# Graph message passing, linear attention and a top-two mixture of experts

A Trainium2 kernel in raw Bass, and a series of changes to it. Each change is traced through the code, then its result is given.

The kernel runs as phases of raw engine streams: `rank` orders the edges by the 128-row tile of `src`, `mix` computes linear attention and the rows `z_d`, `graph` gathers and sums edge rows, and `route`, `experts` and `combine` run a top-two expert layer. The running node rows stay in SBUF as `acc3`, 49 tiles of 128 rows by 256 columns, and matmul results pass through PSUM banks. Most phases use `paired`, which alternates two buffers by `s.u` over an odd number of steps, so each engine handles one step while another works on the next. Within a block, order between engines comes from explicit semaphores: producers raise them with `then_inc`, consumers call `wait_ge`, and in the step loops the thresholds are computed from the step index. Much dependent work within one engine goes through a `Chain`, which counts instructions and waits for its own count.

## The inputs

The reference program's inputs, by name, type and shape:

~~~text
x: float32 [6250, 256]
src: int32 [100000]
dst: int32 [100000]
edge_weight: float32 [100000]
L0_gnn_W: float32 [256, 256]
L0_gnn_b: float32 [256]
L0_mix_Wq: float32 [256, 256]
L0_mix_Wkv: float32 [512, 256]
L0_mix_Wproj: float32 [256, 256]
L0_mix_bproj: float32 [256]
L0_ffn_Wg: float32 [8, 256]
L0_ffn_bg: float32 [8]
L0_ffn_W1: float32 [8, 1024, 256]
L0_ffn_b1: float32 [8, 1024]
L0_ffn_W2: float32 [8, 256, 1024]
L0_ffn_b2: float32 [8, 256]
~~~

## The kernel

This version passes the check below. Parts that the changes do not touch are left out, as marked.

~~~python
import numpy as np
import concourse.bass as bass
from concourse import mybir
from contextlib import ExitStack
F32, F16, I32, U32, U16 = (mybir.dt.float32, mybir.dt.float16, mybir.dt.int32, mybir.dt.uint32, mybir.dt.uint16)
ALU = mybir.AluOpType
ACT = mybir.ActivationFunctionType
AX = mybir.AxisListType
P = 128
N, D = 6250, 256
NT = -(-N // P)
TAIL = N - (NT - 1) * P
NP = NT * P
E = 100000
EF = E // P
EC = EF + 1
ER = E - EF * P
ETM = (E + NT * (P - 1)) // P
UG, HG, QG = 12, 6, 6
ET = -(-ETM // (2 * UG)) * 2 * UG
W = 3
US = 17
assert EC % (2 * US) == 0
NE, H, TOP = 8, 1024, 2
MT = (TOP * N + NE * (P - 1)) // P
HB = H // P
DH = D // P
HEAD = 32
EPS = 1e-5
DEN_MIN = 1e-6
MISC = 3924
CH = DH * NE * H // 1024
class Arena:
    def __init__(self, t, cols):
# ... lines 35 to 44 left out
def matrix(a, n, m):
    return a.rearrange("p (n m) -> p n m", n=n, m=m)
class Chain:
# ... lines 48 to 55 left out
    def add(self, ins):
        self.k += 1
        ins.then_inc(self.sem, 1)
    def sync(self):
        self.e.wait_ge(self.sem, self.n + self.k)
    def link(self, ins):
        self.add(ins)
        self.sync()
def build(nc, A, out, stage=9):
    ctx = ExitStack()
    with ctx:
        c = Core()
        c.sem = lambda name: ctx.enter_context(nc.semaphore(name))
        sb = lambda name, n, dt=F32: ctx.enter_context(nc.sbuf_tensor(name, [P, n], dt))
# ... lines 70 to 84 left out
        ps = ctx.enter_context(nc.psum_tensor("ps", [P, 8 * 512], F32))
# ... lines 86 to 92 left out
        dram = lambda name, shape, dt=F32: nc.dram_tensor(name, shape, dt).ap()
# ... lines 94 to 109 left out
def dump(nc, c, out, stage):
    s = c.sem("dump")
    with nc.Block() as block:
        @block.sync
        def _(e):
            if stage == 1:
                e.dma_start(out[0:512, :].rearrange("(p a) d -> p (a d)", p=P)[:, 0:782], c.pos[:, 0:782].bitcast(F32)).then_inc(s, 16)
                e.wait_ge(s, 16)
            else:
                e.dma_start(out[0:(NT - 1) * P, :].rearrange("(t p) d -> p t d", p=P), c.acc3[:, 0:NT - 1, :]).then_inc(s, 16)
                e.wait_ge(s, 16)
                e.dma_start(out[(NT - 1) * P:N, :], c.acc3[0:TAIL, NT - 1, :]).then_inc(s, 16)
                e.wait_ge(s, 32)
def rank(nc, c, A):
# ... lines 124 to 152 left out
    def choose(e, b, u):
        e.wait_ge(s_pre, b + 1)
        e.copy_predicated(place, onehot[:, b, :].bitcast(U16), c.wide[u + 1][:, 0:EC]).then_inc(s_pos, 1)
        e.wait_ge(s_pos, b + 1)
    def places(e, b, u, free):
# ... lines 158 to 166 left out
        def _(e):
            for t, a in inputs:
                e.dma_start(t[:, 0:EF], a[0:EF * P].rearrange("(p t) -> p t", p=P)).then_inc(s_load, 16)
            e.wait_ge(s_preset, 3)
            for t, a in inputs:
                e.dma_start(t[0:ER, EF:EC], a[EF * P:E].rearrange("(p t) -> p t", t=1)).then_inc(s_load, 16)
            e.wait_ge(s_blank, 2)
            e.dma_start(c.rec_d.rearrange("(p t) w -> p (t w)", p=P), blanks.rearrange("p t w -> p (t w)")).then_inc(s_out, 16)
            e.wait_ge(s_blkrow, 1)
            e.dma_start(c.blk_d, blk_row[0:1, :]).then_inc(s_out, 16)
            e.wait_ge(s_out, 32)
        @block.gpsimd
        def _(e):
            g = Chain(e, s_g)
            iota = lambda t, n: g.add(e.iota(t, pattern=[[1, n]], base=0, channel_multiplier=0,
                                             allow_small_or_imprecise_dtypes=True))
            select = lambda t, op, base, pattern, by: e.affine_select(
                out=t, in_=t, compare_op=op, fill=0.0, base=base, pattern=pattern, channel_multiplier=by).then_inc(s_k, 1)
            iota(number, 64)
            iota(tile_no, ET)
            iota(c.column, P)
            g.add(e.memset(pick1, 1.0))
            g.add(e.memset(c.ident, 1.0))
            g.add(e.memset(before_f, 1.0))
            g.add(e.memset(few, 1.0))
            g.add(e.memset(band, 0.0))
            g.sync()
            e.memset(band[:, P - 1:P], 1.0).then_inc(s_k, 1)
            select(pick1, ALU.is_equal, 0, [[-1, NT], [0, P]], 1)
            select(c.ident, ALU.is_equal, 0, [[-1, P]], 1)
            select(before_f, ALU.is_gt, 0, [[1, P]], -1)
            select(few, ALU.is_gt, NT - 1, [[0, 2]], -1)
            e.wait_ge(s_load, 96)
            e.tensor_copy(rec[:, :, 0], dst).then_inc(s_rec, 1)
            e.tensor_copy(rec[:, :, 2], wgt).then_inc(s_rec, 1)
# ... lines 202 to 253 left out
        def _(e):
            e.wait_ge(s_k, 8)
            for x, y in cols:
                e.matmul(counts[:, x:y], band[:, P:2 * P], band[:, P:P + y - x], start=True, stop=False)
            with e.Fori(0, NT // 7) as i:
                for u in range(7):
                    b = i * 7 + u
                    e.wait_ge(s_hot, b + 1)
                    for x, y in cols:
                        e.matmul(counts[:, x:y], band[:, bass.ds(P - 1 - b, P)], onehot[:, bass.ds(b, 1), x:y],
                                 start=False, stop=False)
            for x, y in cols:
                l = e.matmul(counts[:, x:y], band[:, P:2 * P], band[:, P:P + y - x], start=False, stop=True)
            l.then_inc(s_cnt, 1)
            e.wait_ge(s_til, 1)
            e.matmul(starts[:, 0:1], before_f, tiles_f[:, 0:1], start=True, stop=True).then_inc(s_sta, 1)
            e.wait_ge(s_end, 1)
            e.matmul(row[0:1, 0:512], few[:, 0:1], started[:, 0:512], start=True, stop=True)
            e.matmul(row[0:1, 512:ET], few[:, 0:1], started[:, 512:ET], start=True, stop=True).then_inc(s_row, 1)
            e.wait_ge(s_base, 1)
            places(e, 0, 0, False)
            places(e, 1, 1, False)
            with e.Fori(1, (NT - 1) // 2) as i:
                for u in range(2):
                    places(e, i * 2 + u, u, True)
            places(e, NT - 1, 0, True)
class Step:
# ... lines 281 to 287 left out
    def later(self, n):
        return Step(self.j + n // 2, self.u)
    def prev(self):
        return Step(self.j - 1 + self.u, 1 - self.u)
def paired(e, steps, body, chain=None, per=0):
    assert steps % 2
    body(Step(0, 0))
    body(Step(0, 1))
    with e.Fori(1, steps // 2) as j:
        if chain:
            chain.enter(j - 1, 2 * per)
        for u in range(2):
            body(Step(j, u))
    if chain:
        chain.leave(steps // 2 - 1)
    body(Step(steps // 2, 0, False))
# ... lines 304 to 320 left out
def mix(nc, c, A):
# ... lines 322 to 351 left out
    S = lambda name: c.sem("mix_" + name)
# ... lines 353 to 366 left out
    RAW = [("w1T", 0), ("w1T", 1), ("w2T", 0), ("w2T", 1)]
# ... lines 368 to 375 left out
    def norm(e, s):
        if not s.fresh:
            e.wait_ge(s_tr, s.i - 1)
        e.tensor_scalar(xn[s.u], c.acc3[:, bass.ds(s.i, 1), :], mean[:, bass.ds(s.i, 1)], rstd[:, bass.ds(s.i, 1)],
                        ALU.subtract, ALU.mult).then_inc(s_xn, 1)
    def features(e, s):
        if s.more:
            norm(e, s.next())
        e.wait_ge(s_qk, s.i + 1)
        e.tensor_scalar(low, qk_ps[s.u], 0.0, None, ALU.min).then_inc(s_low, 1)
        if not s.fresh:
            e.wait_ge(s_ctx, s.i - 1)
# ... lines 388 to 396 left out
    def xt_copy(e, s):
        e.wait_ge(s_tr, s.i + 1)
        if not s.fresh:
            e.wait_ge(s_vz, s.i - 1)
        e.copy(xT[s.u], matrix(tr_ps[s.u][:, 0:D], DH, P)).then_inc(s_xt, 1)
    def copies(e, s):
        if s.more:
            xt_copy(e, s.next())
        e.wait_ge(s_low, s.i + 1)
        if not s.zero:
            e.wait_ge(s_kf, s.i)
        e.activation(ex, low, ACT.Exp).then_inc(s_ex, 1)
        e.wait_ge(s_vz, s.i + 1)
        if not s.fresh:
            e.wait_ge(s_ctx, s.i - 1)
        if not s.more:
            for h in range(DH):
                e.copy(vo[s.u][:, h, P:P + 1], valid)
        e.copy(vo[s.u][:, :, 0:P], matrix(vz_ps[s.u][:, 0:D], DH, P)).then_inc(s_vo, 1)
        if not s.fresh:
            e.wait_ge(s_zs[s.u], 16 * s.j)
        e.copy(zo[s.u], vz_ps[s.u][:, D:2 * D]).then_inc(s_zo, 1)
    def turn(e, s):
        e.wait_ge(s_xn, s.i + 1)
        if not s.fresh:
            e.wait_ge(s_xt, s.i - 1)
# ... lines 423 to 457 left out
    def out_proj(e, s):
# ... lines 459 to 463 left out
        for h in range(DH):
            e.matmul(vz_ps[s.u][:, 0:D], aT[s.u][:, h, :], wp[:, h, :], start=h == 0, stop=False)
        e.matmul(vz_ps[s.u][:, 0:D], ones[0:2, :], bias[0:2, :], start=False, stop=True).then_inc(s_pj, 1)
    with nc.Block() as block:
        @block.sync
        def _(e):
            e.wait_ge(s_x0, 1)
            e.dma_start(c.acc3[:, 0:last, :], A["x"][0:last * P, :].rearrange("(t p) d -> p t d", p=P)).then_inc(s_x, 16)
            e.dma_start(c.acc3[0:TAIL, last, :], A["x"][last * P:N, :]).then_inc(s_x, 16)
            e.dma_start(wq, A["q_wT"]).then_inc(s_w, 16)
            e.dma_start(wk, A["kv_wT"][:, :, 0:D]).then_inc(s_w, 16)
# ... lines 475 to 483 left out
            e.dma_start(raw, flat["w1T"][:, 8192:16384]).then_inc(s_raw, 16)
            def store(s):
                e.wait_ge(s_zo, s.i + 1)
                e.dma_start(c.z_d[bass.ds(s.i * P, P), :], zo[s.u]).then_inc(s_zs[s.u], 16)
# ... lines 488 to 504 left out
        def _(e):
            g = Chain(e, s_g)
            g.add(e.memset(spare, 0.0))
            g.add(e.memset(valid, 1.0))
            g.sync()
            e.affine_select(out=valid, in_=valid, compare_op=ALU.is_gt, fill=0.0, base=TAIL,
                            pattern=[[0, 1]], channel_multiplier=-1).then_inc(s_k, 1)
            rec = matrix(c.rec[:, 0:EC * W], EC, W)
            def scatter(j, first, tail=False):
                for u in range(2):
                    if not first:
                        e.wait_ge(s_sc[u], 16 * US * j)
                    at = (j * 2 + u) * US
                    g.add(e.tensor_copy(to[u], c.pos[:, bass.ds(at, US)]))
                    g.add(e.tensor_copy(matrix(what[u], US, W), rec[:, bass.ds(at, US), :]))
                    carry(e, g, spare)
                    for n in range(US):
                        k = ER if tail and u == 1 and n == US - 1 else P
                        e.indirect_dma_start(out=c.rec_d, out_offset=bass.IndirectOffsetOnAxis(ap=to[u][0:k, n:n + 1], axis=0),
                                             in_=what[u][0:k, n * W:n * W + W], in_offset=None).then_inc(s_sc[u], 16)
            trips = EC // (2 * US)
            scatter(0, True)
            with e.Fori(1, trips - 1) as j:
                g.enter(j - 1, 6)
                scatter(j, False)
            g.leave(trips - 2)
            scatter(trips - 1, False, True)
            for u in range(2):
                e.wait_ge(s_sc[u], 16 * US * trips)
        @block.vector
        def _(e):
            v = Chain(e, s_v)
            e.memset(c.acc3[:, last, :], 0.0).then_inc(s_x0, 1)
            e.memset(zeros, 0.0).then_inc(s_ones, 1)
            e.memset(biases, 0.0).then_inc(s_b10, 1)
# ... lines 540 to 592 left out
            def low_part(layer, j, u):
                k = j * 2 + u
                e.wait_ge(s_hi, CH * layer + k + 1)
                e.scalar_tensor_tensor(out=pieces(layer, 1, k), in0=shaped(layer, part[u]), scalar=c.scale[:, layer:layer + 1],
                                       in1=pieces(layer, 0, k), op0=ALU.mult, op1=ALU.subtract).then_inc(s_lo, 1)
# ... lines 598 to 602 left out
        def _(e):
            e.wait_ge(s_var, 1)
            e.activation(std, var, ACT.Sqrt).then_inc(s_std, 1)
            xt_copy(e, Step(0, 0))
            e.wait_ge(s_k, 1)
            e.wait_ge(s_ones, 4)
            paired(e, NT, lambda s: copies(e, s))
            e.wait_ge(s_scale, 1)
            for layer in range(2):
                with e.Fori(0, CH // 2) as j:
                    for u in range(2):
                        k = j * 2 + u
                        e.wait_ge(s_part[u], 16 * (CH // 2 * layer + j + 1))
                        e.activation(pieces(layer, 0, k), shaped(layer, part[u]), ACT.Copy,
                                     scale=c.scale[:, layer:layer + 1]).then_inc(s_hi, 1)
        @block.tensor
        def _(e):
            e.wait_ge(s_w, 16 * 7)
            e.wait_ge(s_ones, 4)
            e.matmul(ctx_ps, zeros[:, 0:P], matrix(zeros[:, 0:DH * (P + 1)], DH, P + 1), start=True, stop=False)
            turn(e, Step(0, 0))
            paired(e, NT, lambda s: project(e, s))
            context_sum(e, Step(NT // 2, 0))
            e.matmul(ctx_ps, zeros[:, 0:P], matrix(zeros[:, 0:DH * (P + 1)], DH, P + 1), start=False, stop=True).then_inc(s_ctx, 1)
            e.wait_ge(s_bd, 1)
            e.wait_ge(s_zo, NT)
            attend(e, Step(0, 0))
            paired(e, NT, lambda s: out_proj(e, s))
            e.wait_ge(s_bmax, 1)
            e.transpose(c.bank[7][0:2, 0:P], most2, c.ident).then_inc(s_mt, 1)
            e.wait_ge(s_mr, 1)
            e.matmul(c.bank[7][:, 256:260], ones[0:2, :], both[0:2, :], start=True, stop=True).then_inc(s_mb, 1)
def graph(nc, c):
    misc = Arena(c.misc, MISC)
# ... lines 637 to 641 left out
    S = lambda name: c.sem("graph_" + name)
# ... lines 643 to 646 left out
    with nc.Block() as block:
        @block.sync
        def _(e):
            e.dma_start(c.rec[:, :], c.rec_d.rearrange("(p t) w -> p (t w)", p=P)).then_inc(s_rec, 16)
            e.dma_start(c.pos[0:1, :], c.blk_d).then_inc(s_blk, 16)
        def fetch(e, q, u):
            part = slice(u * UG, (u + 1) * UG) if isinstance(q, int) else bass.ds(q * UG, UG)
            e.copy(idx[u], rec[:, part, 0]).then_inc(s_idx, 1)
            e.copy(near[u], rec_f[:, part, 1:3]).then_inc(s_near, 1)
        @block.scalar
        def _(e):
            e.wait_ge(s_rec, 16)
            fetch(e, 0, 0)
            fetch(e, 1, 1)
            with e.Fori(1, turns // 2) as j:
                for u in range(2):
                    q = j * 2 + u
                    e.wait_ge(s_mm[UG - 1], q - 1)
                    fetch(e, q, u)
        def gather(e, g, q, u):
            for k in range(UG):
                if k % QG == 0:
                    if k == 0:
                        e.wait_ge(s_idx, q + 1)
                    if not (isinstance(q, int) and q == 0):
                        e.wait_ge(s_mm[k + QG - 1], q)
                    carry(e, g, spare)
                e.indirect_dma_start(out=rows[k], out_offset=None, in_=c.z_d,
                                     in_offset=bass.IndirectOffsetOnAxis(ap=idx[u][:, k:k + 1], axis=0)).then_inc(s_row[k], 16)
        @block.gpsimd
        def _(e):
            g = Chain(e, s_g)
            gather(e, g, 0, 0)
            gather(e, g, 1, 1)
            with e.Fori(1, turns // 2) as j:
                g.enter(j - 1, 2 * UG // QG)
                for u in range(2):
                    gather(e, g, j * 2 + u, u)
            g.leave(turns // 2 - 1)
# ... lines 686 to 689 left out
        def _(e):
            e.wait_ge(s_near, 1)
            e.wait_ge(s_blk, 16)
            for k in range(LEAD):
                one_hot(e, 0, k)
            def turn(q, u, more=True):
                _, starts = nc.values_load_multi_w_load_instructions(
                    c.pos[0:1, bass.ds(q * UG, UG)], engines=[mybir.EngineType.DVE], min_val=0, max_val=(NT - 1) * D)
                for k in range(UG):
                    n = k + LEAD
                    if n == UG and more:
                        e.wait_ge(s_near, q + 2)
                    if n < UG:
                        one_hot(e, u, n)
                    elif more:
                        one_hot(e, 1 - u, n - UG)
                    rows_of = c.acc[:, bass.ds(starts[k], D)]
                    e.wait_ge(s_mm[k], q + 1)
                    if k:
                        e.wait_ge(s_add[k - 1], q + 1)
                    elif not (isinstance(q, int) and q == 0):
                        e.wait_ge(s_add[UG - 1], q)
                    e.tensor_tensor(rows_of, rows_of, c.bank[k % HG][:, 0:D], ALU.add).then_inc(s_add[k], 1)
            turn(0, 0)
            turn(1, 1)
            with e.Fori(1, turns // 2 - 1) as j:
                turn(j * 2, 0)
                turn(j * 2 + 1, 1)
            turn(turns - 2, 0)
            turn(turns - 1, 1, False)
        @block.tensor
        def _(e):
            with e.Fori(0, turns) as q:
                for k in range(UG):
                    e.wait_ge(s_hot, q * UG + k + 1)
                    e.wait_ge(s_row[k], 16 * (q + 1))
                    e.matmul(c.bank[k % HG][:, 0:D], hot[k % HG], rows[k], start=True, stop=True).then_inc(s_mm[k], 1)
def route(nc, c, A):
    misc, more, pos = Arena(c.misc, MISC), Arena(c.rec, ET * W), Arena(c.pos, ET)
    more.t = c.rec[:, :].bitcast(F32)
    pos.t = c.pos[:, :].bitcast(F32)
    c.prob = [pos.take(NT) for _ in range(TOP)]
    c.slot = [pos.take(NT, I32) for _ in range(TOP)]
    c.experts = matrix(pos.take((MT + 1) * 2, I32), (MT + 1) // 2, 4)
    c.token = pos.take(MT, I32)
# ... lines 735 to 737 left out
    mean, var, std, rstd = (more.take(NT) for _ in range(4))
    scores = matrix(more.take(NT * NE), NT, NE)
    shared = more.at
    wg = matrix(more.take(DH * NE), DH, NE)
    bg, ones = more.take(NE), more.take(P)
    xn = [misc.take(D) for _ in range(2)]
    xT = [matrix(misc.take(D), DH, P) for _ in range(2)]
    tok = [misc.take(2 * D, F16) for _ in range(2)]
    S = lambda name: c.sem("route_" + name)
    s_w, s_v, s_var, s_std, s_ones, s_xn, s_tr, s_xt, s_gate, s_hi, s_lo = map(S, (
        "weights", "vector", "var", "std", "ones", "xn", "tr", "xt", "gate", "hi", "lo"))
    s_score = S("score")
    s_st = [S("store0"), S("store1")]
    def score(e, s):
        e.wait_ge(s_gate, s.i + 1)
        e.copy(scores[:, bass.ds(s.i, 1), :], g_ps[s.u][:, 0:NE].rearrange("p (a t) -> p a t", a=1)).then_inc(s_score, 1)
    tr_ps, g_ps, bg_ps = [c.bank[4], c.bank[5]], [c.bank[0], c.bank[1]], c.bank[2][:, 0:NE]
    def norm(e, s):
        if not s.fresh:
            e.wait_ge(s_tr, s.i - 1)
            e.wait_ge(s_lo, s.i - 1)
        e.tensor_scalar(xn[s.u], c.acc3[:, bass.ds(s.i, 1), :], mean[:, bass.ds(s.i, 1)], rstd[:, bass.ds(s.i, 1)],
                        ALU.subtract, ALU.mult).then_inc(s_xn, 1)
    def turn(e, s):
        e.wait_ge(s_xn, s.i + 1)
        if not s.fresh:
            e.wait_ge(s_xt, s.i - 1)
        for h in range(DH):
            l = e.transpose(tr_ps[s.u][:, h * P:h * P + P], xn[s.u][:, h * P:h * P + P], c.ident)
        l.then_inc(s_tr, 1)
    def gate(e, s):
        if s.more:
            turn(e, s.next())
        e.wait_ge(s_xt, s.i + 1)
        if not s.fresh:
            e.wait_ge(s_score, s.i - 1)
        for h in range(DH):
            l = e.matmul(g_ps[s.u][:, 0:NE], xT[s.u][:, h, :], wg[:, h, :], start=h == 0, stop=h == DH - 1)
        l.then_inc(s_gate, 1)
    with nc.Block() as block:
        @block.sync
        def _(e):
            e.dma_start(wg, A["gate_wT"]).then_inc(s_w, 16)
            e.dma_start(bg[0:1, :], A["gate_b"]).then_inc(s_w, 16)
            def store(s):
                e.wait_ge(s_lo, s.i + 1)
                e.dma_start(c.tok_d[bass.ds(s.i * P, P), :], tok[s.u]).then_inc(s_st[s.u], 16)
            paired(e, NT, store)
            e.wait_ge(s_st[0], 16 * (NT // 2 + 1))
            e.wait_ge(s_st[1], 16 * (NT // 2))
        @block.vector
        def _(e):
            v = Chain(e, s_v)
            e.memset(ones, 1.0).then_inc(s_ones, 1)
            stats(e, v, c, st, mean, var, s_var)
            e.wait_ge(s_std, 1)
            v.link(e.reciprocal(rstd, std))
            norm(e, Step(0, 0))
            def split(s):
                if s.more:
                    norm(e, s.next())
                e.wait_ge(s_hi, s.i + 1)
                e.tensor_tensor(tok[s.u][:, D:2 * D], xn[s.u], tok[s.u][:, 0:D], ALU.subtract).then_inc(s_lo, 1)
            paired(e, NT, split)
        @block.scalar
        def _(e):
            e.wait_ge(s_var, 1)
            e.activation(std, var, ACT.Sqrt).then_inc(s_std, 1)
            def copies(s):
                e.wait_ge(s_xn, s.i + 1)
                if not s.fresh:
                    e.wait_ge(s_st[s.u], 16 * s.j)
                e.copy(tok[s.u][:, 0:D], xn[s.u]).then_inc(s_hi, 1)
                e.wait_ge(s_tr, s.i + 1)
                if not s.fresh:
                    e.wait_ge(s_gate, s.i - 1)
                e.copy(xT[s.u], matrix(tr_ps[s.u][:, 0:D], DH, P)).then_inc(s_xt, 1)
                if not s.zero:
                    score(e, s.prev())
            paired(e, NT, copies)
            score(e, Step(NT // 2, 0))
        @block.tensor
        def _(e):
            e.wait_ge(s_w, 32)
            e.wait_ge(s_ones, 1)
            e.matmul(bg_ps, ones[0:1, :], bg[0:1, :], start=True, stop=True)
            turn(e, Step(0, 0))
            paired(e, NT, lambda s: gate(e, s))
    misc.at = 0
    more.at = shared
    share = c.share
    hot = [matrix(more.take(NT * NE), NT, NE) for _ in range(TOP)]
    mask16 = matrix(more.take(NE * NT, F16), NE, NT)
    ones16 = more.take(P, F16)
    slots, after = matrix(misc.take(NE * NT), NE, NT), matrix(misc.take(NE * NT), NE, NT)
    by_token = matrix(misc.take(NT * NE), NT, NE)
    ones_row = misc.take(NE * NT)
    slot_f = [misc.take(NT) for _ in range(TOP)]
    last_e, past, tiles, ends, shift = (misc.take(NE) for _ in range(5))
    tiles_i = misc.take(2 * NE, I32)
    begun = matrix(misc.take(MT * (NE - 1)), MT, NE - 1)
    order = misc.take(MT)
    gap, ex, total = (misc.take(NT) for _ in range(3))
    best = [misc.take(NT) for _ in range(TOP)]
    rank_of = more.take(NE)
    lead = more.take(NT)
    above, sums = matrix(c.bank[0][:, 0:NE * NT], NE, NT), matrix(c.bank[1][:, 0:NE * NT], NE, NT)
    flat = lambda a: a.rearrange("p a b -> p (a b)")
    turned = lambda a: a.rearrange("p a b -> p b a")
    col = lambda a: a.rearrange("p (t a) -> p t a", a=1)
    s_c, s_mask, s_cnt, s_gap, s_ex = map(S, ("chain2", "mask", "counts", "gap", "ex"))
    with nc.Block() as block:
        @block.vector
        def _(e):
            v = Chain(e, s_c)
            v.add(e.memset(ones16, 1.0))
            v.add(e.memset(ones_row, 1.0))
            v.add(e.memset(past, 0.0))
            v.link(e.tensor_scalar(rank_of, c.column[:, 0:NE], -1.0, float(NE), ALU.mult, ALU.add))
            wide = [P, NT, NE]
            v.link(e.tensor_tensor(scores, scores, bg_ps.rearrange("p (a e) -> p a e", a=1).to_broadcast(wide), ALU.add))
            for k in range(TOP):
                v.link(e.tensor_reduce(best[k], scores, AX.X, ALU.max))
                v.link(e.tensor_tensor(hot[k], scores, col(best[k]).to_broadcast(wide), ALU.is_equal))
                v.link(e.tensor_tensor(by_token, hot[k], rank_of.rearrange("p (a e) -> p a e", a=1).to_broadcast(wide), ALU.mult))
                v.link(e.tensor_reduce(lead, by_token, AX.X, ALU.max))
                v.link(e.tensor_tensor(hot[k], by_token, col(lead).to_broadcast(wide), ALU.is_equal))
                if k == 0:
                    v.link(e.scalar_tensor_tensor(out=scores, in0=hot[0], scalar=-3e38, in1=scores, op0=ALU.mult, op1=ALU.add))
            e.tensor_tensor(gap, best[1], best[0], ALU.subtract).then_inc(s_gap, 1)
            for k in range(TOP):
                v.add(e.tensor_scalar(hot[k][:, NT - 1, :], hot[k][:, NT - 1, :], c.valid, None, ALU.mult))
            v.sync()
            e.tensor_tensor(turned(mask16), hot[0], hot[1], ALU.add).then_inc(s_mask, 1)
            e.wait_ge(s_ex, 1)
            v.link(e.tensor_scalar(total, ex, 1.0, None, ALU.add))
            v.link(e.reciprocal(c.prob[0], total))
            v.link(e.tensor_tensor(c.prob[1], ex, c.prob[0], ALU.mult))
            v.add(e.tensor_tensor(share, hot[0], col(c.prob[0]).to_broadcast([P, NT, NE]), ALU.mult))
            v.link(e.tensor_tensor(by_token, hot[1], col(c.prob[1]).to_broadcast([P, NT, NE]), ALU.mult))
            v.link(e.tensor_tensor(share, share, by_token, ALU.add))
            e.wait_ge(s_cnt, 1)
# ... lines 880 to 882 left out
            v.add(e.tensor_tensor(slots, after, sums, ALU.subtract))
            v.link(e.tensor_tensor(tiles, last_e, past, ALU.subtract))
            v.link(e.tensor_tensor(slots, slots, above, ALU.add))
            v.link(e.tensor_scalar(tiles_i[:, 0:NE], tiles, P - 1.0, None, ALU.add))
            v.link(e.tensor_scalar(tiles_i[:, NE:2 * NE], tiles_i[:, 0:NE], 7, None, ALU.logical_shift_right))
            v.link(e.tensor_copy(tiles, tiles_i[:, NE:2 * NE]))
            v.link(e.tensor_tensor_scan(ends, ones_row[:, 0:NE], tiles, 0.0, ALU.mult, ALU.add))
            v.link(e.tensor_tensor(shift, ends, tiles, ALU.subtract))
            v.link(e.scalar_tensor_tensor(out=shift, in0=shift, scalar=float(P), in1=past, op0=ALU.mult, op1=ALU.subtract))
            v.link(e.tensor_tensor(slots, slots, col(shift).to_broadcast([P, NE, NT]), ALU.add))
            for k in range(TOP):
                v.link(e.tensor_tensor(by_token, hot[k], turned(slots), ALU.mult))
                v.link(e.tensor_reduce(slot_f[k], by_token, AX.X, ALU.add))
                v.link(e.tensor_copy(c.slot[k], slot_f[k]))
            v.link(e.tensor_tensor(begun, col(c.column[:, 0:MT]).to_broadcast([P, MT, NE - 1]),
                                   ends[:, 0:NE - 1].rearrange("p (a e) -> p a e", a=1).to_broadcast([P, MT, NE - 1]), ALU.is_ge))
            v.link(e.tensor_reduce(order, begun, AX.X, ALU.add))
# ... lines 900 to 904 left out
        def _(e):
            e.wait_ge(s_gap, 1)
            e.activation(ex, gap, ACT.Exp).then_inc(s_ex, 1)
        @block.tensor
        def _(e):
            e.wait_ge(s_mask, 1)
            e.wait_ge(s_c, 1)
            e.matmul(flat(above), c.before, flat(mask16), start=True, stop=True)
            e.matmul(flat(sums), ones16, flat(mask16), start=True, stop=True).then_inc(s_cnt, 1)
# ... lines 914 to 924 left out
    with nc.Block() as block:
        @block.gpsimd
        def _(e):
            for k in range(TOP):
                e.iota(number[k], pattern=[[TOP * P, NT]], base=k + 1, channel_multiplier=TOP,
                       allow_small_or_imprecise_dtypes=True).then_inc(s_n, 1)
            e.iota(nowhere, pattern=[[P, MT]], base=TOP * NP, channel_multiplier=1,
                   allow_small_or_imprecise_dtypes=True).then_inc(s_n, 1)
        @block.vector
        def _(e):
            v = Chain(e, s_c3)
            e.wait_ge(s_n, TOP + 1)
            for k in range(TOP):
                v.add(e.tensor_tensor(number[k][:, NT - 1:NT], number[k][:, NT - 1:NT], c.valid, ALU.mult))
# ... lines 939 to 941 left out
                v.link(e.tensor_copy(flat(tile_f[k]), part))
            def hots(g, first=False):
                some = lambda a: a[:, bass.ds(g, 1), :].rearrange("p a (t b) -> p (a t) b", b=1)
                for k in range(TOP):
# ... lines 946 to 949 left out
                    v.link(e.tensor_tensor(hot_tile[k], c.column[:, 0:MT].rearrange("p (a t) -> p a t", a=1).to_broadcast([P, 7, MT]),
                                           some(tile_f[k]).to_broadcast([P, 7, MT]), ALU.is_equal))
                    e.tensor_tensor(hot_tile[k], hot_tile[k], some(matrix(number[k], NT // 7, 7)).to_broadcast([P, 7, MT]), ALU.mult).then_inc(s_rows, 1)
            hots(0, True)
            with e.Fori(1, NT // 7) as g:
# ... lines 955 to 968 left out
        def _(e):
            def sums(g, start=False, stop=False):
                for k in range(TOP):
                    e.wait_ge(s_rows, g * TOP + k + 1)
                    for n in range(7):
                        l = e.matmul(who, hot_row[k][:, n, :], hot_tile[k][:, n, :], start=start and k == n == 0,
                                     stop=stop and k == TOP - 1 and n == 6)
                    l.then_inc(s_used[k], 1)
            sums(0, start=True)
            with e.Fori(1, NT // 7 - 1) as g:
                sums(g)
            sums(NT // 7 - 1, stop=True)
def experts(nc, c, A):
# ... lines 982 to 992 left out
    S = lambda name: c.sem("experts_" + name)
# ... lines 994 to 998 left out
    AHEAD = 4
# ... lines 1000 to 1005 left out
    BEHIND = ((), (), (0,), (1,), (2,), (3, 4), (5,), (6, 7))
# ... lines 1007 to 1047 left out
    def result(e, s):
# ... lines 1049 to 1051 left out
        e.activation(y2[s.u], y_ps[s.u][:, D:2 * D], ACT.Copy, scale=c.descale[:, 1:2]).then_inc(s_y2, 1)
    def total(e, s):
        e.wait_ge(s_y2, s.i + 1)
        e.scalar_tensor_tensor(out=y[s.u], in0=y_ps[s.u][:, 0:D], scalar=c.descale[:, 1:2], in1=y2[s.u],
                               op0=ALU.mult, op1=ALU.add).then_inc(s_y, 1)
    with nc.Block() as block:
        @block.sync
        def _(e):
            e.wait_ge(s_b0, 1)
            e.dma_start(bias_f[0:NE, :], A["b1"]).then_inc(s_b, 16)
            e.dma_start(bias_f[32:32 + NE, :], A["b1"]).then_inc(s_b, 16)
        @block.gpsimd
        def _(e):
# ... lines 1065 to 1093 left out
            for i in range(MT - AHEAD, MT):
                scatter(Step(i // 2, i % 2))
            e.wait_ge(s_ys[0], 16 * (MT // 2 + 1))
            e.wait_ge(s_ys[1], 16 * (MT // 2))
        @block.scalar
        def _(e):
            e.wait_ge(s_b, 32)
            e.wait_ge(s_b0, 2)
            e.activation(bias[0:NE, :], bias_f[0:NE, :], ACT.Copy, scale=c.scale[0:NE, 0:1]).then_inc(s_bh, 1)
            e.activation(bias[32:32 + NE, :], bias_f[32:32 + NE, :], ACT.Copy, scale=c.scale[32:32 + NE, 0:1]).then_inc(s_bh, 1)
            def step(s):
                e.wait_ge(s_tr, s.i + 1)
                if not s.fresh:
                    e.wait_ge(s_h, 2 * s.i - 2)
                e.copy(xT[s.u], tr_ps[s.u]).then_inc(s_xt, 1)
                if not s.zero:
                    relu(e, s.prev())
                    if not s.first2:
                        result(e, s.prev().prev())
            paired(e, MT, step)
            relu(e, Step(MT // 2, 0))
            result(e, Step(MT // 2 - 1, 1))
            result(e, Step(MT // 2, 0))
        @block.vector
        def _(e):
            e.memset(bias_f, 0.0).then_inc(s_b0, 1)
            e.memset(bias, 0.0).then_inc(s_b0, 1)
            e.wait_ge(s_bh, 2)
            e.scalar_tensor_tensor(out=bias[32:32 + NE, :], in0=bias_f[32:32 + NE, :], scalar=c.scale[32:32 + NE, 0:1],
                                   in1=bias[32:32 + NE, :], op0=ALU.mult, op1=ALU.subtract).then_inc(s_bias, 1)
            def rest(s):
                for n in range(2):
                    e.wait_ge(s_high, 2 * s.i + 1 + n)
                    if not s.fresh and n == 0:
                        e.wait_ge(s_out, s.i - 1)
                    part = slice(n * half, (n + 1) * half)
                    e.scalar_tensor_tensor(out=low[s.u][:, part, :], in0=h_ps[s.u][:, part, :], scalar=0.0,
                                           in1=high[s.u][:, part, :], op0=ALU.max, op1=ALU.subtract).then_inc(s_low, 1)
                if not s.zero:
                    total(e, s.prev())
            paired(e, MT, rest)
            total(e, Step(MT // 2, 0))
        @block.tensor
        def _(e):
            e.wait_ge(s_bias, 1)
            e.wait_ge(s_sel, 3)
            turn(e, Step(0, 0))
            known = {}
            def step(s):
                if s.u == 0:
                    _, x = nc.values_load_multi_w_load_instructions(
                        c.experts[0:1, bass.ds(s.j, 1), 0:3], engines=[mybir.EngineType.PE], min_val=0, max_val=NE - 1)
                    known[-1], known[0], known[1] = x
                if s.more:
                    turn(e, s.next())
                for m in range(HB):
                    first(e, s, known[s.u], m)
                    if not s.zero:
                        for n in BEHIND[m]:
                            second(e, s.prev(), known[s.u - 1], n)
            paired(e, MT, step)
            for m in range(HB):
                second(e, Step(MT // 2, 0), known[0], m)
def combine(nc, c, A, out):
    G = 7
    steps = NT // G
    big, misc = Arena(c.big, 4 * 8192), Arena(c.misc, MISC)
    ys = [big.take(G * TOP * D).rearrange("p (t k d) -> p t k d", t=G, k=TOP) for _ in range(2)]
    b2 = matrix(big.take(G * D), G, D)
    cb = [misc.take(P) for _ in range(2)]
    cbT = [misc.take(P) for _ in range(2)]
    pairs = -(-G // 2)
    S = lambda name: c.sem("combine_" + name)
    s_b2, s_z, s_cb, s_ct, s_cbT, s_b, s_v, s_o, s_st = map(S, (
        "b2", "zero", "cb", "ct", "cbT", "b", "vector", "o", "store"))
    s_y = [S("y0"), S("y1")]
    b_ps = [matrix(c.bank[m], 2, D) for m in range(pairs)]
    ct_ps = [c.bank[pairs], c.bank[pairs + 1]]
    tiles = lambda s, n, k: bass.ds(s.i * G + n, k)
    with nc.Block() as block:
        @block.sync
        def _(e):
            def load(s):
                if not s.fresh:
                    e.wait_ge(s_o, pairs * (s.i - 1))
                full = G if s.more else G - 1
                for n, size, to in ((s.i * G * P, full * P, ys[s.u][:, 0:full]), (N - TAIL, TAIL, ys[s.u][0:TAIL, G - 1:G])):
                    if size:
                        e.dma_start(to.rearrange("p t k d -> p t (k d)"),
                                    c.y_d[bass.ds(TOP * n, TOP * size), :].rearrange(
                                        "(t p k) d -> p t (k d)", p=min(P, size), k=TOP)).then_inc(s_y[s.u], 16)
                    if s.more:
                        break
            paired(e, steps, load)
        @block.scalar
        def _(e):
            def shares(s):
                if not s.fresh:
                    e.wait_ge(s_ct, s.i - 1)
                e.copy(matrix(cb[s.u][:, 0:G * NE], G, NE), c.share[:, tiles(s, 0, G), :]).then_inc(s_cb, 1)
                if not s.fresh:
                    e.wait_ge(s_b, pairs * (s.i - 1))
                e.wait_ge(s_ct, s.i + 1)
                e.copy(cbT[s.u], ct_ps[s.u][:, 0:P]).then_inc(s_cbT, 1)
            e.wait_ge(s_z, 3)
            for t in range(G):
                e.dma_start(b2[t * NE:t * NE + NE, t, :], A["b2"]).then_inc(s_b2, 16)
            paired(e, steps, shares)
        @block.gpsimd
        def _(e):
            with e.Fori(0, steps - 1) as i:
                e.wait_ge(s_o, pairs * (i + 1))
                e.dma_start(out[bass.ds(i * (G * P), G * P), :].rearrange("(t p) d -> p t d", p=P),
                            c.acc3[:, bass.ds(i * G, G), :]).then_inc(s_st, 16)
            e.wait_ge(s_o, pairs * steps)
            e.dma_start(out[N - TAIL - (G - 1) * P:N - TAIL, :].rearrange("(t p) d -> p t d", p=P),
                        c.acc3[:, NT - G:NT - 1, :]).then_inc(s_st, 16)
            e.dma_start(out[N - TAIL:N, :], c.acc3[0:TAIL, NT - 1, :]).then_inc(s_st, 16)
            e.wait_ge(s_st, 16 * (steps + 1))
        @block.vector
        def _(e):
            v = Chain(e, s_v)
            for t in (cb[0], cb[1], b2):
                e.memset(t, 0.0).then_inc(s_z, 1)
            def add(s):
                e.wait_ge(s_y[s.u], 16 * (s.j + (1 if s.more else 2)))
                for k in range(TOP):
                    for n in range(G):
                        t = tiles(s, n, 1)
                        a = c.acc3[:, t, :]
                        l = e.scalar_tensor_tensor(out=a, in0=ys[s.u][:, n:n + 1, k, :], scalar=c.prob[k][:, t], in1=a,
                                                   op0=ALU.mult, op1=ALU.add)
                        v.add(l)
                    v.sync()
                for m in range(pairs):
                    e.wait_ge(s_b, pairs * s.i + m + 1)
                    k = min(2, G - 2 * m)
                    a = c.acc3[:, tiles(s, 2 * m, k), :]
                    e.tensor_tensor(a, b_ps[m][:, 0:k, :], a, ALU.add).then_inc(s_o, 1)
            paired(e, steps, add, v, TOP * G)
        @block.tensor
        def _(e):
            e.wait_ge(s_b2, 16 * G)
            def bias(s):
                e.wait_ge(s_cb, s.i + 1)
                if not s.fresh:
                    e.wait_ge(s_cbT, s.i - 1)
                e.transpose(ct_ps[s.u][:, 0:P], cb[s.u], c.ident).then_inc(s_ct, 1)
                e.wait_ge(s_cbT, s.i + 1)
                for n in range(G):
                    if n % 2 == 0 and not s.zero:
                        e.wait_ge(s_o, pairs * (s.i - 1) + n // 2 + 1)
                    l = e.matmul(b_ps[n // 2][:, n % 2, :], cbT[s.u], b2[:, n, :], start=True, stop=True)
                    if n % 2 or n == G - 1:
                        l.then_inc(s_b, 1)
            paired(e, steps, bias)
_INS = ["x", "src", "dst", "edge_weight", "gnn_wT", "gnn_b", "q_wT", "kv_wT", "proj_wT", "proj_b",
        "gate_wT", "gate_b", "w1T", "b1", "w2T", "b2"]
def kernel(**inputs):
    import numpy as _np
    import concourse.bacc as _bacc
    from concourse import mybir as _mybir
    from concourse.bass_utils import run_bass_kernel_spmd as _run
    a = {k.replace("L0_", ""): _np.asarray(v) for k, v in inputs.items()}
    rows = lambda w: w.reshape(DH, P, -1).transpose(1, 0, 2)
    lay = {"x": a["x"], "src": a["src"], "dst": a["dst"], "edge_weight": a["edge_weight"],
           "gnn_wT": rows(a["gnn_W"].T), "gnn_b": a["gnn_b"].reshape(1, D),
# ... lines 1261 to 1265 left out
           "w2T": a["ffn_W2"].transpose(2, 0, 1).reshape(HB, P, NE * D).transpose(1, 0, 2),
           "b2": a["ffn_b2"]}
    nc = _bacc.Bacc("TRN2", target_bir_lowering=False, num_devices=1)
    arrays, args = {}, {}
    for name in _INS:
        arrays["in_" + name] = _np.ascontiguousarray(lay[name])
        args[name] = nc.dram_tensor("in_" + name, lay[name].shape, _mybir.dt.from_np(lay[name].dtype),
                                    kind="ExternalInput").ap()
    out = nc.dram_tensor("out0", (N, D), F32, kind="ExternalOutput").ap()
    build(nc, args, out, STAGE)
    return _run(nc, [arrays], core_ids=[0]).results[0]["out0"]
STAGE = 4
~~~

## The check

Each version is built for the chip and then run in the instruction-level simulator with its race detector on. The run must end, and the outputs must be finite and agree with the reference within bounds. A version can fail by a data race (a PSUM bank conflict among them), a semaphore race, a deadlock, NaN or inf, wrong values, a read of memory that it has not written, or a refusal by the build. The simulator fills memory that was never written with NaN and refuses most reads of bytes that still belong to an earlier tile.

## Change 1, to the kernel above

~~~diff
--- before.py
+++ after.py
@@ -16,7 +16,7 @@
 EC = EF + 1
 ER = E - EF * P
 ETM = (E + NT * (P - 1)) // P
-UG, HG, QG = 12, 6, 6
+UG, HG, QG = 12, 6, 4
 ET = -(-ETM // (2 * UG)) * 2 * UG
 W = 3
 US = 17
@@ -751,7 +751,7 @@
     def score(e, s):
         e.wait_ge(s_gate, s.i + 1)
         e.copy(scores[:, bass.ds(s.i, 1), :], g_ps[s.u][:, 0:NE].rearrange("p (a t) -> p a t", a=1)).then_inc(s_score, 1)
-    tr_ps, g_ps, bg_ps = [c.bank[4], c.bank[5]], [c.bank[0], c.bank[1]], c.bank[2][:, 0:NE]
+    tr_ps, g_ps = [c.bank[4], c.bank[5]], [c.bank[0], c.bank[1]]
     def norm(e, s):
         if not s.fresh:
             e.wait_ge(s_tr, s.i - 1)
@@ -772,8 +772,8 @@
         if not s.fresh:
             e.wait_ge(s_score, s.i - 1)
         for h in range(DH):
-            l = e.matmul(g_ps[s.u][:, 0:NE], xT[s.u][:, h, :], wg[:, h, :], start=h == 0, stop=h == DH - 1)
-        l.then_inc(s_gate, 1)
+            e.matmul(g_ps[s.u][:, 0:NE], xT[s.u][:, h, :], wg[:, h, :], start=h == 0, stop=False)
+        e.matmul(g_ps[s.u][:, 0:NE], ones[0:1, :], bg[0:1, :], start=False, stop=True).then_inc(s_gate, 1)
     with nc.Block() as block:
         @block.sync
         def _(e):
@@ -804,14 +804,13 @@
             e.wait_ge(s_var, 1)
             e.activation(std, var, ACT.Sqrt).then_inc(s_std, 1)
             def copies(s):
-                e.wait_ge(s_xn, s.i + 1)
-                if not s.fresh:
-                    e.wait_ge(s_st[s.u], 16 * s.j)
-                e.copy(tok[s.u][:, 0:D], xn[s.u]).then_inc(s_hi, 1)
                 e.wait_ge(s_tr, s.i + 1)
                 if not s.fresh:
                     e.wait_ge(s_gate, s.i - 1)
                 e.copy(xT[s.u], matrix(tr_ps[s.u][:, 0:D], DH, P)).then_inc(s_xt, 1)
+                if not s.fresh:
+                    e.wait_ge(s_st[s.u], 16 * s.j)
+                e.copy(tok[s.u][:, 0:D], xn[s.u]).then_inc(s_hi, 1)
                 if not s.zero:
                     score(e, s.prev())
             paired(e, NT, copies)
@@ -820,7 +819,6 @@
         def _(e):
             e.wait_ge(s_w, 32)
             e.wait_ge(s_ones, 1)
-            e.matmul(bg_ps, ones[0:1, :], bg[0:1, :], start=True, stop=True)
             turn(e, Step(0, 0))
             paired(e, NT, lambda s: gate(e, s))
     misc.at = 0
@@ -855,7 +853,6 @@
             v.add(e.memset(past, 0.0))
             v.link(e.tensor_scalar(rank_of, c.column[:, 0:NE], -1.0, float(NE), ALU.mult, ALU.add))
             wide = [P, NT, NE]
-            v.link(e.tensor_tensor(scores, scores, bg_ps.rearrange("p (a e) -> p a e", a=1).to_broadcast(wide), ALU.add))
             for k in range(TOP):
                 v.link(e.tensor_reduce(best[k], scores, AX.X, ALU.max))
                 v.link(e.tensor_tensor(hot[k], scores, col(best[k]).to_broadcast(wide), ALU.is_equal))
@@ -1129,9 +1126,10 @@
                     part = slice(n * half, (n + 1) * half)
                     e.scalar_tensor_tensor(out=low[s.u][:, part, :], in0=h_ps[s.u][:, part, :], scalar=0.0,
                                            in1=high[s.u][:, part, :], op0=ALU.max, op1=ALU.subtract).then_inc(s_low, 1)
-                if not s.zero:
-                    total(e, s.prev())
+                if not s.zero and not s.first2:
+                    total(e, s.prev().prev())
             paired(e, MT, rest)
+            total(e, Step(MT // 2 - 1, 1))
             total(e, Step(MT // 2, 0))
         @block.tensor
         def _(e):
@@ -1164,8 +1162,8 @@
     cbT = [misc.take(P) for _ in range(2)]
     pairs = -(-G // 2)
     S = lambda name: c.sem("combine_" + name)
-    s_b2, s_z, s_cb, s_ct, s_cbT, s_b, s_v, s_o, s_st = map(S, (
-        "b2", "zero", "cb", "ct", "cbT", "b", "vector", "o", "store"))
+    s_b2, s_z, s_cb, s_ct, s_cbT, s_b, s_v, s_read, s_o, s_st = map(S, (
+        "b2", "zero", "cb", "ct", "cbT", "b", "vector", "read", "o", "store"))
     s_y = [S("y0"), S("y1")]
     b_ps = [matrix(c.bank[m], 2, D) for m in range(pairs)]
     ct_ps = [c.bank[pairs], c.bank[pairs + 1]]
@@ -1202,10 +1200,10 @@
         @block.gpsimd
         def _(e):
             with e.Fori(0, steps - 1) as i:
-                e.wait_ge(s_o, pairs * (i + 1))
+                e.wait_ge(s_o, i + 1)
                 e.dma_start(out[bass.ds(i * (G * P), G * P), :].rearrange("(t p) d -> p t d", p=P),
                             c.acc3[:, bass.ds(i * G, G), :]).then_inc(s_st, 16)
-            e.wait_ge(s_o, pairs * steps)
+            e.wait_ge(s_o, steps)
             e.dma_start(out[N - TAIL - (G - 1) * P:N - TAIL, :].rearrange("(t p) d -> p t d", p=P),
                         c.acc3[:, NT - G:NT - 1, :]).then_inc(s_st, 16)
             e.dma_start(out[N - TAIL:N, :], c.acc3[0:TAIL, NT - 1, :]).then_inc(s_st, 16)
@@ -1216,6 +1214,12 @@
             for t in (cb[0], cb[1], b2):
                 e.memset(t, 0.0).then_inc(s_z, 1)
             def add(s):
+                for m in range(pairs):
+                    e.wait_ge(s_b, pairs * s.i + m + 1)
+                    k = min(2, G - 2 * m)
+                    a = c.acc3[:, tiles(s, 2 * m, k), :]
+                    l = e.tensor_tensor(a, b_ps[m][:, 0:k, :], a, ALU.add).then_inc(s_read, 1)
+                e.wait_ge(s_read, pairs * s.i + pairs)
                 e.wait_ge(s_y[s.u], 16 * (s.j + (1 if s.more else 2)))
                 for k in range(TOP):
                     for n in range(G):
@@ -1223,14 +1227,13 @@
                         a = c.acc3[:, t, :]
                         l = e.scalar_tensor_tensor(out=a, in0=ys[s.u][:, n:n + 1, k, :], scalar=c.prob[k][:, t], in1=a,
                                                    op0=ALU.mult, op1=ALU.add)
-                        v.add(l)
-                    v.sync()
-                for m in range(pairs):
-                    e.wait_ge(s_b, pairs * s.i + m + 1)
-                    k = min(2, G - 2 * m)
-                    a = c.acc3[:, tiles(s, 2 * m, k), :]
-                    e.tensor_tensor(a, b_ps[m][:, 0:k, :], a, ALU.add).then_inc(s_o, 1)
-            paired(e, steps, add, v, TOP * G)
+                        if k < TOP - 1:
+                            v.add(l)
+                        elif n == G - 1:
+                            l.then_inc(s_o, 1)
+                    if k < TOP - 1:
+                        v.sync()
+            paired(e, steps, add, v, G)
         @block.tensor
         def _(e):
             e.wait_ge(s_b2, 16 * G)
@@ -1242,7 +1245,7 @@
                 e.wait_ge(s_cbT, s.i + 1)
                 for n in range(G):
                     if n % 2 == 0 and not s.zero:
-                        e.wait_ge(s_o, pairs * (s.i - 1) + n // 2 + 1)
+                        e.wait_ge(s_read, pairs * (s.i - 1) + n // 2 + 1)
                     l = e.matmul(b_ps[n // 2][:, n % 2, :], cbT[s.u], b2[:, n, :], start=True, stop=True)
                     if n % 2 or n == G - 1:
                         l.then_inc(s_b, 1)
~~~

This change sets `QG` to 4, moves the gate bias into the `g_ps` accumulation, reorders `copies` in `route`, defers `total` by one step, and in `combine` adds `b_ps` first, with `s_read` and one `s_o` increment per step. Two things are to be checked: whether `bias` overwrites `b_ps` only after `add` has read it, and whether every `s_o` wait, `load`'s included, matches the increments `add` makes.

In `bias`, the matmuls of pair `n // 2` wait for `s_read` at `pairs * (s.i - 1) + n // 2 + 1`. `add` raises `s_read` once per pair, on the `tensor_tensor` that reads `b_ps[m]`. With `pairs` at 4, that count is reached by pair `m` of the step before, so `b_ps` is overwritten only after it has been read.

`add` now raises `s_o` once per step, on the `scalar_tensor_tensor` with `k` 1 and `n` 6. The stores wait for `i + 1` and for `steps`, which fits. `load` still has `e.wait_ge(s_o, pairs * (s.i - 1))`.

For steps 0 and 1 that threshold is not above 0, so both loads go out and `add` completes both steps, leaving `s_o` at 2. For step 2 the sync engine waits for 4. The vector engine, in step 2, waits for `s_y[0]` at 16 * (1 + 1) = 32, where 16 stands. The step 2 load is the next to add to it, and only `add` in steps 2 and 3 could lift `s_o` to 4. Neither engine moves.

Verdict: it deadlocks.

Result: the version deadlocked.

~~~text
DeadlockException: Deadlock detected!
simulate(): machine quiescent with 14 timeline(s) still parked — deadlock:
  Core 0: DVE waits for SP, SP waits for DVE.
  The program has branches, so an instruction said to be still to come may never run.
  Core 0: DVE is stuck at I-7894 (FusedRegOps, just before kernel.py:1228): combine_y0 (Sem254) is 16 and must be >= 32. SP I-6680 (DMACopy, kernel.py:1180) would add 16, but comes 1 instruction after I-7881, where SP is stuck; 2 more instructions would add to it.
  Core 0: SP is stuck at I-7881 (FusedRegOps, just before kernel.py:1180): combine_o (Sem252) is 2 and must be >= 4. DVE I-7025 (TensorScalarPtr, kernel.py:1228) would add 1, but comes 28 instructions after I-7894, where DVE is stuck; 2 more instructions would add to it.
[cut]
~~~

## Change 2, to the kernel above

~~~diff
--- before.py
+++ after.py
@@ -804,14 +804,13 @@
             e.wait_ge(s_var, 1)
             e.activation(std, var, ACT.Sqrt).then_inc(s_std, 1)
             def copies(s):
-                e.wait_ge(s_xn, s.i + 1)
-                if not s.fresh:
-                    e.wait_ge(s_st[s.u], 16 * s.j)
-                e.copy(tok[s.u][:, 0:D], xn[s.u]).then_inc(s_hi, 1)
                 e.wait_ge(s_tr, s.i + 1)
                 if not s.fresh:
                     e.wait_ge(s_gate, s.i - 1)
                 e.copy(xT[s.u], matrix(tr_ps[s.u][:, 0:D], DH, P)).then_inc(s_xt, 1)
+                if not s.fresh:
+                    e.wait_ge(s_st[s.u], 16 * s.j)
+                e.copy(tok[s.u][:, 0:D], xn[s.u]).then_inc(s_hi, 1)
                 if not s.zero:
                     score(e, s.prev())
             paired(e, NT, copies)
~~~

In `route`, this change makes the scalar engine's `copies` fill `xT` before `tok`, and drops its explicit wait on `s_xn`. Two things are to be checked: whether `s_tr` reaching `s.i + 1` implies that `norm` has finished writing `xn[s.u]` before the `tok` copy reads it, and whether the new order of the waits on `s_tr`, `s_gate` and `s_st` leaves no cycle among the engines.

`norm` raises `s_xn` on the instruction that writes `xn[s.u]`. `turn` executes `e.wait_ge(s_xn, s.i + 1)` before its transposes of `xn[s.u]`, and the last of these raises `s_tr`. A count of `s.i + 1` on `s_tr` therefore stands behind the same count on `s_xn`, and the `tok` copy reads finished data. The next `norm` on that buffer waits for `s_lo`, whose subtraction in `split` waited for `s_hi` from this copy.

For step i, `copies` first needs `s_tr` at i + 1. That `turn` needs `s_xt` at i - 1 and `norm` for i, which needs `s_lo` at i - 1; `copies` of step i - 2 feeds both. `s_gate` at i - 1 also rests on `s_xt` at i - 1. `s_st[s.u]` at `16 * s.j` counts the earlier stores of that buffer, the newest behind `s_lo` of step i - 2. `score` for step i - 1 needs `s_gate` at i, whose `gate` needs `s_xt` at i, raised in step i - 1, and `s_score` at i - 2, raised in step i - 2. Each wait leads back to an earlier step of `copies`, so no cycle forms.

Verdict: it passes the check.

Result: the version passed the check.

## Change 3, to the kernel above

~~~diff
--- before.py
+++ after.py
@@ -16,7 +16,7 @@
 EC = EF + 1
 ER = E - EF * P
 ETM = (E + NT * (P - 1)) // P
-UG, HG, QG = 12, 6, 6
+UG, HG, QG = 12, 6, 4
 ET = -(-ETM // (2 * UG)) * 2 * UG
 W = 3
 US = 17
~~~

This change sets `QG` from 6 to 4, so `gather` waits and calls `carry` once for every four row fetches instead of every six. Two things are to be checked: whether the wait on `s_mm[k + QG - 1]` covers the reads of all `rows` buffers that the group refills, and whether `2 * UG // QG` in `g.enter` equals the chain increments made per loop trip.

With `UG` 12 and `QG` 4, `gather` waits at `k` 0, 4 and 8, on `s_mm[3]`, `s_mm[7]` and `s_mm[11]`, each for the count `q`. The tensor loop raises `s_mm[k]` once per turn, on the matmul that reads `rows[k]`, in order of `k`. The Trainium skill's page "TensorE: Matmul & The Clock Gate" states that matmuls complete in program order. `s_mm[3]` at `q` thus shows that `rows[0]` to `rows[3]` of turn `q - 1` have been read; the other waits cover 4 to 7 and 8 to 11. All twelve fetches of turn `q - 1` are issued before these waits, so none depends on a later fetch.

`carry` is called three times per `gather`, and a loop trip holds two gathers, which makes six calls. In `mix`, `scatter` makes two `g.add` calls and one `carry` for each of two `u` under `g.enter(j - 1, 6)`, so a `carry` counts one. `2 * UG // QG` is 24 // 4 = 6, the increments of one trip.

Verdict: it passes the check.

Result: the version passed the check.

## Change 4, to the kernel above

This one passes the check and is taken as given; a later change starts from it.

~~~diff
--- before.py
+++ after.py
@@ -1129,9 +1129,10 @@
                     part = slice(n * half, (n + 1) * half)
                     e.scalar_tensor_tensor(out=low[s.u][:, part, :], in0=h_ps[s.u][:, part, :], scalar=0.0,
                                            in1=high[s.u][:, part, :], op0=ALU.max, op1=ALU.subtract).then_inc(s_low, 1)
-                if not s.zero:
-                    total(e, s.prev())
+                if not s.zero and not s.first2:
+                    total(e, s.prev().prev())
             paired(e, MT, rest)
+            total(e, Step(MT // 2 - 1, 1))
             total(e, Step(MT // 2, 0))
         @block.tensor
         def _(e):
@@ -1164,8 +1165,8 @@
     cbT = [misc.take(P) for _ in range(2)]
     pairs = -(-G // 2)
     S = lambda name: c.sem("combine_" + name)
-    s_b2, s_z, s_cb, s_ct, s_cbT, s_b, s_v, s_o, s_st = map(S, (
-        "b2", "zero", "cb", "ct", "cbT", "b", "vector", "o", "store"))
+    s_b2, s_z, s_cb, s_ct, s_cbT, s_b, s_v, s_read, s_o, s_st = map(S, (
+        "b2", "zero", "cb", "ct", "cbT", "b", "vector", "read", "o", "store"))
     s_y = [S("y0"), S("y1")]
     b_ps = [matrix(c.bank[m], 2, D) for m in range(pairs)]
     ct_ps = [c.bank[pairs], c.bank[pairs + 1]]
~~~

## Change 5, on top of change 4

~~~diff
--- before.py
+++ after.py
@@ -16,7 +16,7 @@
 EC = EF + 1
 ER = E - EF * P
 ETM = (E + NT * (P - 1)) // P
-UG, HG, QG = 12, 6, 6
+UG, HG, QG = 12, 6, 4
 ET = -(-ETM // (2 * UG)) * 2 * UG
 W = 3
 US = 17
@@ -751,7 +751,7 @@
     def score(e, s):
         e.wait_ge(s_gate, s.i + 1)
         e.copy(scores[:, bass.ds(s.i, 1), :], g_ps[s.u][:, 0:NE].rearrange("p (a t) -> p a t", a=1)).then_inc(s_score, 1)
-    tr_ps, g_ps, bg_ps = [c.bank[4], c.bank[5]], [c.bank[0], c.bank[1]], c.bank[2][:, 0:NE]
+    tr_ps, g_ps = [c.bank[4], c.bank[5]], [c.bank[0], c.bank[1]]
     def norm(e, s):
         if not s.fresh:
             e.wait_ge(s_tr, s.i - 1)
@@ -772,8 +772,8 @@
         if not s.fresh:
             e.wait_ge(s_score, s.i - 1)
         for h in range(DH):
-            l = e.matmul(g_ps[s.u][:, 0:NE], xT[s.u][:, h, :], wg[:, h, :], start=h == 0, stop=h == DH - 1)
-        l.then_inc(s_gate, 1)
+            e.matmul(g_ps[s.u][:, 0:NE], xT[s.u][:, h, :], wg[:, h, :], start=h == 0, stop=False)
+        e.matmul(g_ps[s.u][:, 0:NE], ones[0:1, :], bg[0:1, :], start=False, stop=True).then_inc(s_gate, 1)
     with nc.Block() as block:
         @block.sync
         def _(e):
@@ -804,14 +804,13 @@
             e.wait_ge(s_var, 1)
             e.activation(std, var, ACT.Sqrt).then_inc(s_std, 1)
             def copies(s):
-                e.wait_ge(s_xn, s.i + 1)
-                if not s.fresh:
-                    e.wait_ge(s_st[s.u], 16 * s.j)
-                e.copy(tok[s.u][:, 0:D], xn[s.u]).then_inc(s_hi, 1)
                 e.wait_ge(s_tr, s.i + 1)
                 if not s.fresh:
                     e.wait_ge(s_gate, s.i - 1)
                 e.copy(xT[s.u], matrix(tr_ps[s.u][:, 0:D], DH, P)).then_inc(s_xt, 1)
+                if not s.fresh:
+                    e.wait_ge(s_st[s.u], 16 * s.j)
+                e.copy(tok[s.u][:, 0:D], xn[s.u]).then_inc(s_hi, 1)
                 if not s.zero:
                     score(e, s.prev())
             paired(e, NT, copies)
@@ -820,7 +819,6 @@
         def _(e):
             e.wait_ge(s_w, 32)
             e.wait_ge(s_ones, 1)
-            e.matmul(bg_ps, ones[0:1, :], bg[0:1, :], start=True, stop=True)
             turn(e, Step(0, 0))
             paired(e, NT, lambda s: gate(e, s))
     misc.at = 0
@@ -855,7 +853,6 @@
             v.add(e.memset(past, 0.0))
             v.link(e.tensor_scalar(rank_of, c.column[:, 0:NE], -1.0, float(NE), ALU.mult, ALU.add))
             wide = [P, NT, NE]
-            v.link(e.tensor_tensor(scores, scores, bg_ps.rearrange("p (a e) -> p a e", a=1).to_broadcast(wide), ALU.add))
             for k in range(TOP):
                 v.link(e.tensor_reduce(best[k], scores, AX.X, ALU.max))
                 v.link(e.tensor_tensor(hot[k], scores, col(best[k]).to_broadcast(wide), ALU.is_equal))
@@ -1176,7 +1173,7 @@
         def _(e):
             def load(s):
                 if not s.fresh:
-                    e.wait_ge(s_o, pairs * (s.i - 1))
+                    e.wait_ge(s_o, s.i - 1)
                 full = G if s.more else G - 1
                 for n, size, to in ((s.i * G * P, full * P, ys[s.u][:, 0:full]), (N - TAIL, TAIL, ys[s.u][0:TAIL, G - 1:G])):
                     if size:
@@ -1203,10 +1200,10 @@
         @block.gpsimd
         def _(e):
             with e.Fori(0, steps - 1) as i:
-                e.wait_ge(s_o, pairs * (i + 1))
+                e.wait_ge(s_o, i + 1)
                 e.dma_start(out[bass.ds(i * (G * P), G * P), :].rearrange("(t p) d -> p t d", p=P),
                             c.acc3[:, bass.ds(i * G, G), :]).then_inc(s_st, 16)
-            e.wait_ge(s_o, pairs * steps)
+            e.wait_ge(s_o, steps)
             e.dma_start(out[N - TAIL - (G - 1) * P:N - TAIL, :].rearrange("(t p) d -> p t d", p=P),
                         c.acc3[:, NT - G:NT - 1, :]).then_inc(s_st, 16)
             e.dma_start(out[N - TAIL:N, :], c.acc3[0:TAIL, NT - 1, :]).then_inc(s_st, 16)
@@ -1217,6 +1214,12 @@
             for t in (cb[0], cb[1], b2):
                 e.memset(t, 0.0).then_inc(s_z, 1)
             def add(s):
+                for m in range(pairs):
+                    e.wait_ge(s_b, pairs * s.i + m + 1)
+                    k = min(2, G - 2 * m)
+                    a = c.acc3[:, tiles(s, 2 * m, k), :]
+                    l = e.tensor_tensor(a, b_ps[m][:, 0:k, :], a, ALU.add).then_inc(s_read, 1)
+                e.wait_ge(s_read, pairs * s.i + pairs)
                 e.wait_ge(s_y[s.u], 16 * (s.j + (1 if s.more else 2)))
                 for k in range(TOP):
                     for n in range(G):
@@ -1224,14 +1227,13 @@
                         a = c.acc3[:, t, :]
                         l = e.scalar_tensor_tensor(out=a, in0=ys[s.u][:, n:n + 1, k, :], scalar=c.prob[k][:, t], in1=a,
                                                    op0=ALU.mult, op1=ALU.add)
-                        v.add(l)
-                    v.sync()
-                for m in range(pairs):
-                    e.wait_ge(s_b, pairs * s.i + m + 1)
-                    k = min(2, G - 2 * m)
-                    a = c.acc3[:, tiles(s, 2 * m, k), :]
-                    e.tensor_tensor(a, b_ps[m][:, 0:k, :], a, ALU.add).then_inc(s_o, 1)
-            paired(e, steps, add, v, TOP * G)
+                        if k < TOP - 1:
+                            v.add(l)
+                        elif n == G - 1:
+                            l.then_inc(s_o, 1)
+                    if k < TOP - 1:
+                        v.sync()
+            paired(e, steps, add, v, G)
         @block.tensor
         def _(e):
             e.wait_ge(s_b2, 16 * G)
@@ -1243,7 +1245,7 @@
                 e.wait_ge(s_cbT, s.i + 1)
                 for n in range(G):
                     if n % 2 == 0 and not s.zero:
-                        e.wait_ge(s_o, pairs * (s.i - 1) + n // 2 + 1)
+                        e.wait_ge(s_read, pairs * (s.i - 1) + n // 2 + 1)
                     l = e.matmul(b_ps[n // 2][:, n % 2, :], cbT[s.u], b2[:, n, :], start=True, stop=True)
                     if n % 2 or n == G - 1:
                         l.then_inc(s_b, 1)
~~~

This change sets `QG` to 4, moves the gate bias into the `g_ps` accumulation, reorders `copies` in `route`, and makes `add` in `combine` apply `b_ps` before `ys`, with `s_read` and one `s_o` increment per step. Two things are to be checked: whether each `s_o` wait matches that count and covers all `G` final adds, and whether `paired`'s `G` equals the `v.add` calls per step.

`s_o` rises on the add with `k` 1 and `n` 6, the last of the step's seven final adds. The Trainium skill's page "PSUM — Partial Sum Buffer" gives VectorE a strict FIFO queue and engine-attached increments that fire on completion, so one count stands for all seven. `load` for step i refills the buffer that `add` read in step i - 2, after which `s_o` is i - 1, the value awaited. The stores wait for `i + 1` and for `steps`. `bias` waits on `s_read`, raised four times per step by the reads of `b_ps[m]`.

`v.add` runs only for `k` 0, seven times per step. `paired` enters the chain with `2 * per`, 14 for the two steps of a trip. `v.sync()` parts `k` 0 from `k` 1, and the wait for `s_read` at `pairs * s.i + pairs` parts both from the `b_ps` adds.

In `route`, the closing matmul with `start=False` adds `bg` once to each `g_ps` row, replacing the removed add. `tok` reads `xn` behind `s_tr`, hence behind `s_xn`. `QG` 4 gives six `carry` calls a trip, equal to 24 // 4.

Verdict: it passes the check.

Result: the version passed the check.

## Change 6, on top of change 5

~~~diff
--- before.py
+++ after.py
@@ -1227,13 +1227,14 @@
                         a = c.acc3[:, t, :]
                         l = e.scalar_tensor_tensor(out=a, in0=ys[s.u][:, n:n + 1, k, :], scalar=c.prob[k][:, t], in1=a,
                                                    op0=ALU.mult, op1=ALU.add)
-                        if k < TOP - 1:
-                            v.add(l)
-                        elif n == G - 1:
-                            l.then_inc(s_o, 1)
-                    if k < TOP - 1:
-                        v.sync()
-            paired(e, steps, add, v, G)
+                        v.add(l)
+                    v.sync()
+                for m in range(pairs):
+                    e.wait_ge(s_b, pairs * s.i + m + 1)
+                    k = min(2, G - 2 * m)
+                    a = c.acc3[:, tiles(s, 2 * m, k), :]
+                    e.tensor_tensor(a, b_ps[m][:, 0:k, :], a, ALU.add).then_inc(s_o, 1)
+            paired(e, steps, add, v, TOP * G)
         @block.tensor
         def _(e):
             e.wait_ge(s_b2, 16 * G)
@@ -1245,7 +1246,7 @@
                 e.wait_ge(s_cbT, s.i + 1)
                 for n in range(G):
                     if n % 2 == 0 and not s.zero:
-                        e.wait_ge(s_read, pairs * (s.i - 1) + n // 2 + 1)
+                        e.wait_ge(s_o, pairs * (s.i - 1) + n // 2 + 1)
                     l = e.matmul(b_ps[n // 2][:, n % 2, :], cbT[s.u], b2[:, n, :], start=True, stop=True)
                     if n % 2 or n == G - 1:
                         l.then_inc(s_b, 1)
~~~

This change puts a `b_ps` loop that increments `s_o` at the end of `add`, chains every `ys` add through `v`, and makes `bias` wait on `s_o` instead of `s_read`. Two things are to be checked: whether each tile of `acc3` receives its `b_ps` term exactly once, and whether the `s_o` thresholds in `load` and the output stores match `pairs` increments per step.

`add` keeps its opening loop, whose `tensor_tensor` adds `b_ps[m]` into `acc3`, and gains a closing loop with the same operands. `bias` refills `b_ps` only after the closing loop's `s_o`, so both loops read the same sums and each tile receives its term twice. That fault lies in values, which are compared only after the run.

`s_o` now rises four times per step, once for each `m`. The store for `i` still waits for `i + 1`, then reads seven tiles, `c.acc3[:, bass.ds(i * G, G), :]`. For `i` 0 the threshold is 1, reached once `m` 0 has written its two tiles. The adds for `m` 1, 2 and 3 then still write five tiles of the same range, and nothing orders the DMA's read after them. The single-tile add of `m` 3 is three instructions past the one awaited, so the read races with it.

`load` keeps `s.i - 1` as well. For step 3 its count of 2 is met inside step 0, before step 1 has read `ys[1]`. That needs `s_o` at 2, so the store, which waits for 1, is released first.

Verdict: it fails with a data race.

Result: the version failed with a data race.

~~~text
RaceCondition: Single-core race (core 0)
READ(acc) without proper synchronization with prior op WRITE(acc) which is DVE instruction #2931, but this READ is only synchronized with DVE instructions through #2928. The current op is SDMA packets on SWDGE queue 0 (qPoolDynamic) engines 0,1,2,3,4,5,6,7,8,9,10,11,12,13,14,15 (#1832 on engine 0).
Prior Instruction I-6833 : DVE TensorTensor wait:S[combine_b]>=4 out=[dt.float32@acc_set+1536:[[12544, 128], [1, 256]]] in=[dt.float32@ps_set+1536:[[4096, 128], [1, 256]], dt.float32@acc_set+1536:[[12544, 128], [1, 256]]] op=AluOpType.add  update:S[combine_o]++1
[cut]
~~~
